# A change to a kernel

A Trainium2 kernel in raw Bass. Each change is traced through the code before it is run; then its result is given, and at the end why.

## The inputs

From the reference program:

~~~python
kernel_name = 'mk_seq_postln_d1_jaxref_r8_6560d0'
~~~

The reference program's inputs, by name, type and shape:

~~~text
L0_attn_x: float32 [8, 1024, 128]
L0_attn_in_proj_w: float32 [128, 772]
L0_attn_conv_w: float32 [4, 512]
L0_attn_conv_b: float32 [512]
L0_attn_norm_w: float32 [256]
L0_attn_out_proj_w: float32 [256, 128]
L0_attn_dt_bias: float32 [4]
L0_attn_A_log: float32 [4]
L0_attn_D: float32 [4]
L0_ffn_router_w: float32 [128, 14]
L0_ffn_rms_w: float32 [14, 128]
L0_ffn_w1: float32 [14, 128, 256]
L0_ffn_w2: float32 [14, 256, 128]
L0_ffn_rms_w_s: float32 [2, 128]
L0_ffn_w1_s: float32 [2, 128, 256]
L0_ffn_w2_s: float32 [2, 256, 128]
~~~

## The kernel

This version passes the check below. Parts that the changes do not touch are left out, as marked.

~~~python
from contextlib import ExitStack
import concourse.bass as bass
from concourse import mybir
F32 = mybir.dt.float32
F32R = mybir.dt.float32r
BF16 = mybir.dt.bfloat16
I32 = mybir.dt.int32
U32 = mybir.dt.uint32
ET = mybir.EngineType
ALU = mybir.AluOpType
ACT = mybir.ActivationFunctionType
AX = mybir.AxisListType
P = 128
BANK = 512
TAPS = 4
TOP_K = 2
LN_EPS = 1e-5
RMS_EPS = 1.1920929e-07
GATE_EPS = 1e-9
A_FLOOR = -200.0
LOG1P_TERMS = 8
AHEAD = 5
HALO_AT = 2
LAG = 16
COMPUTE_SEMAPHORES = (
    "consts", "halo", "state_kept", "xend", "g_rs", "rstd", "row_targets",
    "consts_cast", "w_out_scaled", "rate_negated", "dt_raw_added", "dt_step", "conv", "running", "state",
    "mix", "y_carried", "y_sum", "skip_diag", "gated", "residual", "ln_stats", "shift",
    "logits", "top", "hot", "rows_taken", "shared_added", "w1_scaled", "early_total", "early_table", "table", "slots_turned", "w1_picked",
    "routed_out", "gate", "routed_added",
    "rate", "dt_exp", "chunk_decays", "step_decay", "rows_copied", "xbc_raw", "xbc_silu", "z_silu", "xdt", "g_squares", "bt",
    "gT_copied", "x1", "x2", "xn", "xnT_copied", "hidden_silu", "routed_silu", "gate_exp", "second_scaled",
    "dt_raw", "chunk_sums", "rows_turned", "xbc", "z", "token_major", "gram", "state_add", "y_out", "gT",
    "out_proj", "xnT", "router_out", "rank", "hidden", "down", "slotsT", "routed_hidden", "routed_down",
)
class Once:
    def __init__(self, engine, semaphores):
        self.engine, self.semaphores, self.had = engine, semaphores, {}
    def wait_ge(self, name, value):
        if value > self.had.get(name, 0):
            self.had[name] = value
            self.engine.wait_ge(self.semaphores[name], value)
class BankOrder:
    def __init__(self, banks, uses):
        self.banks, self.uses = banks, uses
        self.place = {use: n for n, use in enumerate(uses)}
    def bank(self, *use):
        return self.banks[self.place[use] % len(self.banks)]
    def before(self, *use):
        n = self.place[use] - len(self.banks)
        return self.uses[n] if n >= 0 else None
def mamba_moe(nc, xT_d, x_d, w_in_d, conv_w_d, conv_b_d, norm_w_d, w_out_d, dt_bias_d, a_log_d,
              d_skip_d, router_d, rms_w_d, w1_d, w2_d, out_d):
    D = xT_d.shape[0]
    TOK = xT_d.shape[1]
    NB = 8
    NC = TOK // P
    CPB = NC // NB
    NT = NC // 4
    TPB = NT // NB
    NH = dt_bias_d.shape[1]
    DI = norm_w_d.shape[1] * P
    HD = DI // NH
    NBLK = conv_b_d.shape[1]
    NE = w1_d.shape[1] // (2 * P)
    NR = router_d.shape[1]
    HB = 2
    NSH = (NE - NR) * HB
    W = 4 * P
    W_IN = w_in_d.shape[1]
    REGION = TOK + P
    SLOT_TILES = (TOP_K * TOK + NR * (P - 1)) // P
    GROUPS = -(-SLOT_TILES // 4)
    NOWHERE = TOP_K * TOK
    ROW = D + 1
    FIRST, LAST = -AHEAD, NC + LAG + 4
    STEPS = ((0, CPB), (CPB, 2 * CPB), (2 * CPB, NC))
    DT_CHAIN = 18
    TURNS = (STEPS[0], STEPS[1], (2 * CPB, 5 * CPB), (5 * CPB, NC))
    GATE_STEPS = 13
    EARLY_EXPERTS, EARLY_ROWS, EARLY_STEPS = 20, 23, 25
    TABLE_EXPERTS, TABLE_ROWS = 27, 34
    NA, NM = 8, 12
    EARLY = (TOP_K * NA * 4 * P - NR * (P - 1)) // P // 8 * 8
    EARLY_GROUPS = EARLY // 4
    LAST_A, LAST_M = (((TOP_K * n * 4 * P + NR * (P - 1)) // P - 1) // 4 for n in (NA, NM))
    ROUTED_AT = [NC + 2, *range(NC + 3, NC + 13, 2), *range(NC + 13, LAST)]
    FILL_AT = EARLY_GROUPS - 2
    TAIL_FROM = LAST_A + 5
    TAIL_BESIDE = min(NM, GROUPS - TAIL_FROM)
    assert TAIL_FROM + NA >= LAST_M + 5
    DT_PARTS = {-3: STEPS[1], **{i - 1: (c0, c0 + 8) for i, c0 in enumerate(reversed(range(*STEPS[2], 8)))}}
    STEPS_FROM = {-2: 1, max(DT_PARTS) + 1: 2}
    DECAYS_AT = {-2: 0, 1: 1, 11: 2}
    dispatched = nc.dram_tensor("dispatched", [(NR + 1) * REGION, D + 1], F32, kind="Internal").ap()
    decay_rows = nc.dram_tensor("decay_rows", [NC * NH, P], F32, kind="Internal").ap()
    returned = nc.dram_tensor("returned", [TOP_K * TOK, D], F32, kind="Internal").ap()
    def at(i, lo, n):
        return 0 <= i - lo < n
    def due(i, n):
        t = (i - n) // 4
        return t if (i - n) % 4 == 0 and 0 <= t < NT else None
    def steps_range(c):
        return 0 if c < STEPS[0][1] else 1 if c < STEPS[1][1] else 2
    def kept_upto(c):
        return c + 1 - (c // CPB + 1)
    def shared_units(i):
        return [i - LAG] if 0 <= i - LAG < NC + 4 else []
    def conv_unit(i, ahead):
        u = i + ahead
        return u if 0 <= u < NT * NBLK else None
    def slot_tiles(gr):
        return range(4 * gr, min(4 * gr + 4, SLOT_TILES))
    def pairs_of(gr):
        return range(2 * gr, (slot_tiles(gr)[-1] // 2) + 1)
    def tiles_upto(gr, ring):
        return 4 * (gr // ring) + len(slot_tiles(gr))
    def routed_step(i):
        return ROUTED_AT.index(i) if i in ROUTED_AT else None
    GROUPS_IN_LOOP = len(ROUTED_AT) - 2
    def tail_step(gr):
        return gr - TAIL_FROM if 0 <= gr - TAIL_FROM < TAIL_BESIDE else None
    TAIL_SETS = [(t, t + 2) for t in range(0, NT - 2, 2)] + [(NT - 2, NT - 1), (NT - 1, NT)]
    def turns_of(group):
        return [n for n, (c0, c1) in enumerate(TURNS) if STEPS[group][0] <= c0 < STEPS[group][1]]
    act_uses, dve_uses = [], []
    for i in range(FIRST, LAST):
        if i in DECAYS_AT:
            act_uses += [("turn", n) for n in turns_of(DECAYS_AT[i])]
            act_uses += [("sums", 3 * DECAYS_AT[i] + n) for n in range(3)]
        if at(i, 1, NC):
            act_uses.append(("z", i - 1))
# ... lines 133 to 162 left out
    with ExitStack() as ctx:
        def sb(name, shape, dt=F32):
            return ctx.enter_context(nc.sbuf_tensor(name, shape, dt))
        xT = sb("xT", [P, TOK])
        x = sb("x", [P, NC, D])
        w_in = sb("w_in", [P, w_in_d.shape[1]])
# ... lines 169 to 177 left out
        rms_w = sb("rms_w", [P, NE])
        w1_shared = sb("w1_shared", [P, NE - NR, HB * P])
        w2_shared = sb("w2_shared", [P, NE - NR, HB, D])
        ident = sb("ident", [P, P])
        ident_heads = sb("ident_heads", [P, NH, P])
# ... lines 183 to 208 left out
        def xbcT(t, k):
            if k < DI // P:
                return x_third[:, k] if t % 3 == 2 else xbcT_area[:, t % 3, k]
            return xbcT_area[:, t % 2, k]
        w2_routed = xbcT_area[:].rearrange("p n k i -> p (n k i)")[:, 0:NR * HB * D].rearrange("p (e f) -> p e f", e=NR)
# ... lines 214 to 234 left out
        filler = sb("filler", [P, ROW])
        xnT = [xT[:, t * W:(t + 1) * W] for t in range(NT)]
        logits = sb("logits", [P, NC, NR])
        top_v = sb("top_v", [P, NC, 8])
# ... lines 239 to 250 left out
        NHID = 2 * NSH - 1
        hid = [sb(f"hid{i}", [P, W]) for i in range(NHID)]
        dt_raw, dt_s, dt_p, dt_q = (hid[i][:, 0:NC * NH].rearrange("p (c h) -> p c h", h=NH) for i in range(4))
        banks = [ctx.enter_context(nc.psum_tensor(f"bank{i}", [P, BANK], F32)) for i in range(8)]
        act_ring, dve_ring = BankOrder(banks[0:3], act_uses), BankOrder(banks[3:6], dve_uses)
        proj_bank, down_bank = banks[6], banks[7]
        def carver(area):
            at = [0]
            def carve(n):
                at[0] += n
                return area[:, at[0] - n:at[0]]
            return carve, at
        slots_in = [sb(f"slots_in{i}", [P, 4, ROW]) for i in range(7)]
        carve, used = carver(xT[:])
        slots_out = [carve(W) for _ in range(3)]
        slotsT = [carve(W) for _ in range(3)]
        w1_now = [carve(HB * P) for _ in range(8)]
        gexp = carve(NC * NR).rearrange("p (c r) -> p c r", c=NC)
        AREA_UNITS = 4 * -(-used[0] // W)
        carve, _ = carver(raw[:].rearrange("p k i -> p (k i)"))
        hidden_r = [carve(W) for _ in range(4)]
        carve, _ = carver(xT[:, 12 * W:16 * W])
        picked = [[carve(W) for _ in range(TOP_K)] for _ in range(2)] + [[hid[2 * i + k][:] for k in range(TOP_K)] for i in range(3)]
        picked = [[a.rearrange("p (c d) -> p c d", c=4) for a in pair] for pair in picked]
        fill_row = sb("fill_row", [P, NR], I32)
        count_i = sb("count_i", [P, 2 * NR], I32)
        TPE, TP = EARLY // 8, -(-(SLOT_TILES - EARLY) // 8)
# ... lines 278 to 292 left out
        before = carve(3 * NR * NR).rearrange("p (s a b) -> p s a b", s=3, a=NR)
# ... lines 294 to 300 left out
        is_in = carve(24 * NR)[0:TP, :].rearrange("p (n r) -> p n r", r=3 * NR)
        span = CPB * P
        small_params = (
            ("dt_bias", dt_bias[:], dt_bias_d), ("a_log", a_log[:], a_log_d), ("d_skip", d_skip[:], d_skip_d),
            ("conv_w", conv_w[:], conv_w_d), ("conv_b", conv_b[:], conv_b_d), ("norm_w", norm_w[:], norm_w_d),
            ("w_out", w_out[:], w_out_d), ("router", router[:, 0:NR], router_d), ("rms_w", rms_w[:], rms_w_d))
        dma_semaphores = (
            [f"{n}_loaded" for n, _, _ in small_params] + [f"xT{b}_loaded" for b in range(NB)]
            + [f"x{b}_loaded" for b in range(NB)] + ["w_in_loaded", "w1_loaded", "w2_loaded", "w1r_loaded", "w2r_loaded",
               "filler_region", "filled", "dispatched0", "dispatched1", "stored", "decay_rows"]
            + [f"decay{b}_loaded" for b in range(len(decay_all))]
            + [f"slots_in{b}" for b in range(len(slots_in))] + [f"returned{b}" for b in range(len(slots_out))]
            + [f"picked{b}" for b in range(len(picked))])
        S = {n: ctx.enter_context(nc.semaphore(n)) for n in (*COMPUTE_SEMAPHORES, *dma_semaphores)}
        block = ctx.enter_context(nc.Block())
        N_CONSTS = 20
        flat = lambda ap: ap.rearrange("p h i -> p (h i)")
        heads = lambda ap: ap.rearrange("p (h e) -> p h e", h=NH)
        per_head = lambda s: s.unsqueeze(2).to_broadcast([P, NH, HD])
        w1_v = w1_d.rearrange("p (e f) -> p e f", e=NE)
        w2_v = w2_d.rearrange("p (e k f) -> p e k f", e=NE, k=HB)
        def released(use):
            kind, n = use
            return {
                "sums": ("chunk_decays", n + 1), "turn": ("rows_copied", n + 1), "z": ("z_silu", n + 1),
                "xb": ("bt", n + 1), "xbc": ("xbc_raw", 2 * n + 2), "gT": ("gT_copied", n + 1), "hidden": ("hidden_silu", n + 1),
                "xnT": ("xnT_copied", n + 1), "routed": ("routed_silu", n + 1),
                "router": ("logits", n + 1), "rank": ("rows_taken", 6 * n + 2), "out": ("y_sum", kept_upto(n)) if n % CPB else ("gated", n + 1),
                "slotsT": ("slots_turned", n + 1), "down": ("routed_out", n + 1),
                "gram": ("state", n - 1) if n >= 2 else ("mix", n + 1),
            }[kind]
        def regs_of(engine, table, n, width, hi):
            _, vals = nc.values_load_multi_w_load_instructions(
                table[n // 8:n // 8 + 1, 0:width], engines=(engine,), min_val=0, max_val=hi,
                skip_runtime_bounds_check_because="worked out from counts")
            return vals
        def experts_of(on, engine, gr):
            if gr < EARLY_GROUPS:
                on.wait_ge("early_table", EARLY_EXPERTS)
                return regs_of(engine, expert_early, 4 * gr, 8, NR - 1)
            on.wait_ge("table", TABLE_EXPERTS)
            return regs_of(engine, expert_late, 4 * gr - EARLY, 8, NR - 1)
        def xbc_free(on, t, k):
            t -= 3 if k < DI // P else 2
            if t >= 0:
                on.wait_ge("y_out" if k != 2 else "gram", 4 * t + 4)
                if k < 3:
                    on.wait_ge("token_major", 4 * t + 4)
        @block.sync
        def sync_program(e):
            on = Once(e, S)
            e.dma_start(w_in[:], w_in_d).then_inc(S["w_in_loaded"], 16)
            e.dma_start(xT[:, 0:span], xT_d[:, 0:span]).then_inc(S["xT0_loaded"], 16)
            for b in range(NB):
                if b:
                    e.dma_start(xT[:, b * span:(b + 1) * span], xT_d[:, b * span:(b + 1) * span]).then_inc(S[f"xT{b}_loaded"], 16)
                e.dma_start(x[:, b * CPB:(b + 1) * CPB, :], x_d[:, b * CPB:(b + 1) * CPB, :]).then_inc(S[f"x{b}_loaded"], 16)
                if b == 1:
                    e.dma_start(w1_shared[:], w1_v[:, NR:]).then_inc(S["w1_loaded"], 16)
                    e.dma_start(w2_shared[:], w2_v[:, NR:]).then_inc(S["w2_loaded"], 16)
            on.wait_ge("consts", N_CONSTS)
            e.dma_start(dispatched[NR * REGION:NR * REGION + P, :], filler[:]).then_inc(S["filler_region"], 16)
            def rows_out(n):
                c0, c1 = TURNS[n]
                on.wait_ge("rows_copied", n + 1)
                e.dma_start(decay_rows[c0 * NH:c1 * NH, :], decay_turned[0:(c1 - c0) * NH, n, :]).then_inc(S["decay_rows"], 16)
            for c in range(NC):
                for n in range(len(TURNS)):
                    if c == max(0, TURNS[n][0] - 2):
                        rows_out(n)
                b = c % len(decay_all)
                on.wait_ge("decay_rows", 16 * (1 + max(n for n in range(len(TURNS)) if TURNS[n][0] <= c)))
                on.wait_ge("running", c + 1 - len(decay_all))
                src = decay_rows[c * NH:(c + 1) * NH, :].unsqueeze(0).to_broadcast([P, NH, P])
                e.dma_start(decay_all[b], src).then_inc(S[f"decay{b}_loaded"], 16)
            def pick(m):
                b = m % len(picked)
                on.wait_ge("routed_added", 5 * (m - len(picked) + 1))
                for k in range(TOP_K):
                    src = returned[k * TOK + m * W:k * TOK + (m + 1) * W, :].rearrange("(c p) d -> p c d", p=P)
                    e.dma_start(picked[b][k], src).then_inc(S[f"picked{b}"], 16)
            def store(u):
                on.wait_ge("x2", 4 * (u + 1))
                e.dma_start(out_d[:, 4 * u:4 * u + 4, :], x[:, 4 * u:4 * u + 4, :]).then_inc(S["stored"], 16)
            def all_returned(upto_group):
                for b in range(len(slots_out)):
                    on.wait_ge(f"returned{b}", 16 * sum(len(slot_tiles(gr)) for gr in range(b, upto_group, len(slots_out))))
            picks_beside = min(NM, GROUPS - len(slots_in) - LAST_A)
            assert LAST_A + NA >= LAST_M
            on.wait_ge("dispatched0", NA // 2 * 8 * 16)
            on.wait_ge("dispatched1", NA // 2 * 8 * 16)
            on.wait_ge("early_table", EARLY_ROWS)
            for gr in range(GROUPS):
                if gr == 1:
                    on.wait_ge("mix", NC)
                    e.dma_start(w1_routed, w1_v[:, 0:NR]).then_inc(S["w1r_loaded"], 16)
                if gr == 2:
                    on.wait_ge("y_out", NC)
                    e.dma_start(w2_routed, w2_d[:, 0:NR * HB * D].rearrange("p (e f) -> p e f", e=NR)).then_inc(S["w2r_loaded"], 16)
                if gr == FILL_AT:
                    on.wait_ge("filler_region", 16)
# ... lines 402 to 415 left out
                if gr % 2 == 0:
                    first_rows = regs_of(ET.SP, row_early, 4 * gr, 8, NR * REGION) if gr < EARLY_GROUPS else regs_of(ET.SP, row_late, 4 * gr - EARLY, 8, NR * REGION)
                for n in range(len(slot_tiles(gr))):
                    e.dma_start(slots_in[b][:, n, :], dispatched[bass.ds(first_rows[4 * (gr % 2) + n], P), :]).then_inc(S[f"slots_in{b}"], 16)
# ... lines 420 to 439 left out
        def pool_program(e):
            on = Once(e, S)
            def const(made):
                made.then_inc(S["consts"])
# ... lines 444 to 464 left out
            def power(dst, src, mul, add, signal, made):
                e.tensor_scalar(dst, src, mul, add, ALU.mult, ALU.add).then_inc(S[signal])
                on.wait_ge(signal, made + 1)
                e.tensor_tensor(dst, dst, neg_half[:, 0:src.shape[1]], ALU.pow).then_inc(S[signal])
            def halos(t, k, taps):
                on.wait_ge("conv", taps)
                two = slice(k, k + 2)
                if t % TPB == 0:
                    e.memset(raw[:, two, 0:TAPS - 1], 0.0).then_inc(S["halo"])
                else:
                    e.tensor_copy(raw[:, two, 0:TAPS - 1], raw[:, two, W:W + TAPS - 1]).then_inc(S["halo"])
            def scale_x(c):
                h = c % 2
                on.wait_ge("xdt", NH * c + NH)
                on.wait_ge("chunk_decays", 3 * steps_range(c) + 3)
                on.wait_ge("state_add", c - 1)
                e.tensor_tensor(xend[h][:].rearrange("p (n s e) -> p n s e", s=2, e=HD), xdt[c % len(xdt)][:].rearrange("p n (s e) -> p n s e", e=HD)[:, :, 0:3:2, :],
                                outof[:, c, :].rearrange("p (n s) -> p n s", s=2).unsqueeze(3).to_broadcast([P, DI // P, 2, HD]), ALU.mult).then_inc(S["xend"])
            def return_rows(gr):
                b, sb_ = gr % len(slots_out), gr % len(slots_in)
                on.wait_ge("routed_out", gr + 1)
                on.wait_ge(f"slots_in{sb_}", 16 * tiles_upto(gr, len(slots_in)))
                for n in range(len(slot_tiles(gr))):
                    e.indirect_dma_start(returned, bass.IndirectOffsetOnAxis(ap=slots_in[sb_][:, n, D:ROW].bitcast(U32), axis=0),
                                         slots_out[b][:, n * P:(n + 1) * P], None, bounds_check=NOWHERE - 1,
                                         oob_is_err=False).then_inc(S[f"returned{b}"], 16)
            def last_scales(s):
                for n, (t0, t1) in enumerate(TAIL_SETS):
                    if t1 == s + 1:
                        on.wait_ge("ln_stats", 8 * (NT + s) + 8)
                        on.wait_ge("shift", NT)
                        of = rstd[:, t0:t1, 0, :]
                        e.tensor_scalar(of, mv[:, 4 * t0:4 * t1, 1].rearrange("p (t c) -> p t c", c=4), 1.0, LN_EPS, ALU.mult, ALU.add).then_inc(S["rstd"])
                        on.wait_ge("rstd", 3 * NT + 2 * n + 1)
                        e.tensor_tensor(of, of, neg_half[:, 0:4 * (t1 - t0)].rearrange("p (t c) -> p t c", c=4), ALU.pow).then_inc(S["rstd"])
            halos(0, 0, 0)
            halos(0, 2, 0)
            for i in range(FIRST, LAST):
# ... lines 503 to 526 left out
                c = i - 2
                if at(i, 2, NC) and c % CPB:
                    on.wait_ge("state", c)
                    on.wait_ge("chunk_decays", 3 * steps_range(c) + 3)
                    e.tensor_tensor(heads(state_kept[:]), heads(state[(c - 1) % 2][:]), per_head(whole[:, c, :]), ALU.mult).then_inc(S["state_kept"])
                if at(i, 1, NC):
                    scale_x(i - 1)
                for n in range(4):
                    t = due(i, 17 + n)
                    if t is not None:
                        per = 4 if t == NT - 1 else 2
                        for m in range(n * per, min((n + 1) * per, 8)):
                            k, c4 = divmod(m, 4)
                            on.wait_ge("rows_taken", 6 * t + 6)
                            on.wait_ge("xn", 5 * t + 5)
                            on.wait_ge("row_targets", t + 1)
                            e.indirect_dma_start(dispatched, bass.IndirectOffsetOnAxis(ap=row_u[t % 2][:, m:m + 1], axis=0),
                                                 rows[t % 3][:, k, c4, :], None).then_inc(S[f"dispatched{t % 2}"], 16)
                n = routed_step(i)
                if n is not None and n >= 2:
                    return_rows(n - 2)
            for gr in range(GROUPS_IN_LOOP, GROUPS):
                return_rows(gr)
                s = tail_step(gr)
                if s is not None:
                    last_scales(s)
            for s in range(TAIL_BESIDE, NT):
                last_scales(s)
        @block.tensor
        def tensor_program(e):
            on = Once(e, S)
            def act_bank(*use):
                if (was := act_ring.before(*use)) is not None:
                    on.wait_ge(*released(was))
                return act_ring.bank(*use)
            def dve_bank(*use):
                if (was := dve_ring.before(*use)) is not None:
                    on.wait_ge(*released(was))
                    if was[0] == "gram" and was[1] < NC:
                        on.wait_ge("mix", was[1] + 1)
                return dve_ring.bank(*use)
            def dt_raws(c0, c1):
                on.wait_ge("w_in_loaded", 16)
                on.wait_ge("dt_raw_added", steps_range(c0))
                for c in reversed(range(c0, c1)):
                    on.wait_ge(f"xT{c // CPB}_loaded", 16)
                    e.matmul(down_bank[:, c * NH:c * NH + P], xT[:, c * P:(c + 1) * P], w_in[:, W_IN - P:], start=True, stop=True).then_inc(S["dt_raw"])
            def chunk_sums(group):
                c0, c1 = STEPS[group]
                on.wait_ge("dt_step", DT_CHAIN * (group + 1))
                on.wait_ge("consts", N_CONSTS)
                for n in turns_of(group):
                    t0, t1 = TURNS[n]
                    on.wait_ge("step_decay", group + 1)
                    bank = act_bank("turn", n)
                    e.transpose(bank[0:(t1 - t0) * NH, 0:P], step_decay[:, t0:t1, :].rearrange("p c h -> p (c h)"), ident[:]).then_inc(S["rows_turned"])
                for n, lhs in enumerate((upto, beyond, ones)):
                    bank = act_bank("sums", 3 * group + n)
                    e.matmul(bank[:, 0:(c1 - c0) * NH], lhs[:], a_log_step[:, c0:c1, :].rearrange("p c h -> p (c h)"),
                             start=True, stop=True).then_inc(S["chunk_sums"])
            def turn_slots(gr):
                b = gr % len(slots_in)
                on.wait_ge(f"slots_in{b}", 16 * tiles_upto(gr, len(slots_in)))
                bank = dve_bank("slotsT", gr)
                for n in range(len(slot_tiles(gr))):
                    tr = e.transpose(bank[:, n * P:(n + 1) * P], slots_in[b][:, n, 0:D], ident[:])
                tr.then_inc(S["slotsT"])
            def routed_hidden(n2):
                bank = act_bank("routed", n2)
                for n in range(2 * n2, min(2 * n2 + 2, SLOT_TILES)):
                    gr, b = n // 4, n % len(w1_now)
                    on.wait_ge("w1_picked", n + 1)
                    on.wait_ge("slots_turned", gr + 1)
                    for k in range(HB):
                        off = (n % 2 * HB + k) * P
                        mm = e.matmul(bank[:, off:off + P], w1_now[b][:, k * P:(k + 1) * P], slotsT[gr % len(slotsT)][:, n % 4 * P:(n % 4 + 1) * P], start=True, stop=True)
                mm.then_inc(S["routed_hidden"])
            experts = []
            def routed_group(gr):
# ... lines 606 to 622 left out
                mm.then_inc(S["routed_down"])
            dt_raws(*STEPS[0])
            for i in range(FIRST, LAST):
                if i in DECAYS_AT:
                    chunk_sums(DECAYS_AT[i])
                c = i - 1
                if at(i, 1, NC):
                    on.wait_ge(f"xT{c // CPB}_loaded", 16)
                    bank = act_bank("z", c)
                    e.matmul(bank[:, 0:DI], xT[:, c * P:(c + 1) * P], w_in[:, 0:DI], start=True, stop=True).then_inc(S["z"])
                c = i
                if at(i, 0, NC):
# ... lines 635 to 641 left out
                if u is not None:
                    t, k = divmod(u, NBLK)
                    on.wait_ge("w_in_loaded", 16)
                    on.wait_ge(f"xT{t // TPB}_loaded", 16)
                    bank = act_bank("xbc", u)
                    e.matmul(bank[:], w_in[:, DI + k * P:DI + (k + 1) * P], xT[:, t * W:(t + 1) * W], start=True, stop=True).then_inc(S["xbc"])
                c = i - 4
                if at(i, 4, NC):
# ... lines 650 to 654 left out
                for u in shared_units(i):
                    if u >= 4:
                        t, c4 = divmod(u - 4, 4)
                        on.wait_ge("hidden_silu", 4 * t + 4)
                        on.wait_ge("w2_loaded", 16)
                        on.wait_ge("shared_added", t)
                        on.wait_ge("dt_raw_added", 3)
                        for n in range(NSH):
                            e_no, k = divmod(n, HB)
                            mm = e.matmul(down_bank[:, c4 * P:(c4 + 1) * P], hid[(4 * t + n) % NHID][:, c4 * P:(c4 + 1) * P], w2_shared[:, e_no, k, :],
                                          start=(n == 0), stop=(n == NSH - 1))
                        mm.then_inc(S["down"])
                    if u < NC:
# ... lines 668 to 671 left out
                        bank = act_bank("hidden", u)
                        e.matmul(bank[:], w1_shared[:, e_no, k * P:(k + 1) * P], xnT[t], start=True, stop=True).then_inc(S["hidden"])
                c = i - 5
                if at(i, 5, NC):
                    on.wait_ge("gT_copied", c + 1)
                    on.wait_ge("w_out_scaled", DI // P)
                    on.wait_ge("residual", 4 * (c // 4))
                    for k in range(DI // P):
                        mm = e.matmul(proj_bank[:, c % 4 * D:(c % 4 + 1) * D], gT[c % 2][:, k, :], w_out[:, k, :], start=(k == 0), stop=(k == DI // P - 1))
                    mm.then_inc(S["out_proj"])
                t = due(i, 12)
                if t is not None:
                    on.wait_ge("xn", 5 * t + 4)
                    bank = act_bank("xnT", t)
                    for k in range(4):
                        tr = e.transpose(bank[:, k * P:(k + 1) * P], rows[t % 3][:, 0, k, 0:D], ident[:])
                    tr.then_inc(S["xnT"])
                t = due(i, 13)
                if t is not None:
                    on.wait_ge("xnT_copied", t + 1)
                    on.wait_ge("router_loaded", 16)
                    bank = dve_bank("router", t)
                    for k in range(4):
                        mm = e.matmul(bank[:, k * P:(k + 1) * P], xnT[t][:, k * P:(k + 1) * P], router[:], start=True, stop=True)
                    mm.then_inc(S["router_out"])
                t = due(i, 15)
                if t is not None:
                    ch, n5 = chosen[t % 2], 5 * NR
                    on.wait_ge("hot", 3 * t + 3)
                    bank = dve_bank("rank", t)
                    e.matmul(bank[:, 0:n5], before_b[:], ch[:].rearrange("p c r -> p (c r)"), start=True, stop=False, skip_group_check=True)
                    for c in range(4):
                        mm = e.matmul(bank[:, (c + 1) * NR:n5].rearrange("p (n r) -> p n r", r=NR), ones_b[:],
                                      ch[:, c:c + 1, :].to_broadcast([P, 4 - c, NR]), start=False, stop=(c == 3), skip_group_check=True)
                    mm.then_inc(S["rank"])
                if i in DT_PARTS:
                    dt_raws(*DT_PARTS[i])
                if at(i, 0, NC + 2):
                    bank = dve_bank("gram", i)
                    c, cs = i, i - 2
                    if c < NC:
                        t, off = c // 4, (c % 4) * P
                        on.wait_ge("xbc_silu", NBLK * t + 4)
                        e.matmul(bank[:, DI:DI + P], xbcT(t, 2)[:, off:off + P], xbcT(t, 3)[:, off:off + P], start=True, stop=True).then_inc(S["gram"])
                    if cs >= 0:
                        on.wait_ge("xend", cs + 1)
                        e.matmul(bank[:, 0:DI], bt[cs % len(bt)][:], xend[cs % 2][:], start=True, stop=True).then_inc(S["state_add"])
                c = i - 2
                if at(i, 2, NC):
                    t, off, h = c // 4, (c % 4) * P, c % 2
                    on.wait_ge("mix", c + 1)
                    on.wait_ge("xdt", NH * c + NH)
                    bank = dve_bank("out", c)
                    on.wait_ge("skip_diag", NH)
                    for n in range(DI // P):
                        e.matmul(bank[:, n * P:(n + 1) * P], xbcT(t, n)[:, off:off + P], skip_diag[:, n, :], start=(n == 0), stop=False, skip_group_check=True)
                    for k in range(NH):
                        n, zero_first = divmod(k, 2)
                        mm = e.matmul(bank[:, n * P:(n + 1) * P], mix[h][:, k, :], xdt[c % len(xdt)][:, n, zero_first * HD:zero_first * HD + P],
                                      start=False, stop=True, skip_group_check=True)
                    if c % CPB:
                        on.wait_ge("state", c)
                        mm = e.matmul(bank[:, DI:2 * DI], xbcT(t, 3)[:, off:off + P], state[(c - 1) % 2][:], start=False, stop=True, skip_group_check=True)
                    mm.then_inc(S["y_out"])
                n = routed_step(i)
                if n == 0:
                    for gr in range(2):
# ... lines 739 to 747 left out
        def scalar_program(e):
            on = Once(e, S)
            for n, dst, src in small_params:
                e.dma_start(dst, src).then_inc(S[f"{n}_loaded"], 16)
            on.wait_ge("a_log_loaded", 16)
            e.activation(a_rate[:], a_log[:], ACT.Exp).then_inc(S["rate"])
            def dt_exp(group):
                c0, c1 = STEPS[group]
                on.wait_ge("dt_step", DT_CHAIN * group + 1)
                e.activation(dt_s[:, c0:c1, :], dt_q[:, c0:c1, :], ACT.Exp).then_inc(S["dt_exp"])
            def chunk_decays(group):
                c0, c1 = STEPS[group]
                on.wait_ge("dt_step", DT_CHAIN * (group + 1))
                e.activation(step_decay[:, c0:c1, :], a_log_step[:, c0:c1, :], ACT.Exp).then_inc(S["step_decay"])
                on.wait_ge("consts", N_CONSTS)
                for n in turns_of(group):
                    t0, t1 = TURNS[n]
                    on.wait_ge("rows_turned", n + 1)
                    e.activation(decay_turned[0:(t1 - t0) * NH, n, 1:P], act_ring.bank("turn", n)[0:(t1 - t0) * NH, 1:P], ACT.Copy).then_inc(S["rows_copied"])
                for n, dst in enumerate((into, outof, whole)):
                    on.wait_ge("chunk_sums", 3 * group + n + 1)
                    e.activation(dst[:, c0:c1, :].rearrange("p c h -> p (c h)"), act_ring.bank("sums", 3 * group + n)[:, 0:(c1 - c0) * NH],
                                 ACT.Exp).then_inc(S["chunk_decays"])
            def normalise(t, signal):
                for c in range(4):
                    e.activation(x[:, 4 * t + c, :], x[:, 4 * t + c, :], ACT.Identity, scale=rstd[:, t, 0, c:c + 1], bias=shift[:, t, 0, c:c + 1]).then_inc(S[signal])
            def routed_silu(gr):
                on.wait_ge("early_table", EARLY_STEPS)
                for n2 in pairs_of(gr):
                    on.wait_ge("routed_hidden", n2 + 1)
                    was = n2 - len(hidden_r)
                    if was >= 0:
                        on.wait_ge("routed_down", was // 2 + 1)
                    cols = slice(0, min(2, SLOT_TILES - 2 * n2) * HB * P)
                    e.activation(hidden_r[n2 % len(hidden_r)][:, cols], act_ring.bank("routed", n2)[:, cols], ACT.Silu).then_inc(S["routed_silu"])
            def by_token(s):
                scaled = (s,) if s < NM else (NM, NM + 1) if s == NM else (s + 1,)
                for m in scaled:
                    if m < NT:
                        b = m % len(picked)
                        on.wait_ge(f"picked{b}", 32 * (m // len(picked) + 1))
                        on.wait_ge("gate", GATE_STEPS)
                        for c in range(4):
                            e.activation(picked[b][1][:, c, :], picked[b][1][:, c, :], ACT.Copy, scale=pick_v[:, 4 * m + c, 1:2]).then_inc(S["second_scaled"])
                if 0 <= s - 2 < NT:
                    on.wait_ge("shift", NT + s - 1)
                    normalise(s - 2, "x2")
            dt_exp(0)
            for i in range(FIRST, LAST):
                if i in DECAYS_AT:
                    chunk_decays(DECAYS_AT[i])
                if i in STEPS_FROM:
                    dt_exp(STEPS_FROM[i])
# ... lines 801 to 806 left out
                if at(i, 0, NC):
                    on.wait_ge("token_major", c + 1)
                    on.wait_ge("dt_step", DT_CHAIN * (steps_range(c) + 1))
                    on.wait_ge("consts", N_CONSTS)
                    on.wait_ge("y_out", c + 1 - len(xdt))
# ... lines 812 to 867 left out
                if n is not None and n >= 1:
                    routed_silu(n - 1)
            for gr in range(GROUPS_IN_LOOP, GROUPS):
                if gr == GROUPS_IN_LOOP:
                    on.wait_ge("gate", 6)
                    e.activation(gexp[:], gexp[:], ACT.Exp).then_inc(S["gate_exp"])
                    e.activation(pick_v[:], pick_v[:], ACT.Exp).then_inc(S["gate_exp"])
                if gr + 1 < GROUPS:
                    routed_silu(gr + 1)
                s = tail_step(gr)
                if s is not None:
                    by_token(s)
            for s in range(TAIL_BESIDE, NT + 3):
                by_token(s)
        @block.vector
        def vector_program(e):
            on = Once(e, S)
            on.wait_ge("consts", N_CONSTS)
            e.tensor_copy(ones_b[:], ones[:]).then_inc(S["consts_cast"])
            e.tensor_scalar(next_row[0][:], expert_no, float(REGION), None, ALU.mult).then_inc(S["consts_cast"])
            on.wait_ge("d_skip_loaded", 16)
            for h in range(NH):
                half = slice(h * HD % P, h * HD % P + HD)
                e.tensor_scalar(skip_diag[half, h * HD // P, :], ident[half, :], d_skip[half, h:h + 1], None, ALU.mult).then_inc(S["skip_diag"])
            on.wait_ge("rate", 1)
            e.tensor_scalar(a_rate[:], a_rate[:], -1.0, None, ALU.mult).then_inc(S["rate_negated"])
            def steps_of(group):
                c0, c1 = STEPS[group]
                cut = slice(c0, c1)
                on.wait_ge("dt_bias_loaded", 16)
                on.wait_ge("dt_raw", c1)
                from_bank = down_bank[:, c0 * NH + P - NH:c1 * NH + P - NH].rearrange("p (c h) -> p c h", h=NH)
                e.tensor_tensor(dt_raw[:, cut, :], from_bank, dt_bias[:].unsqueeze(1).to_broadcast([P, c1 - c0, NH]), ALU.add).then_inc(S["dt_raw_added"])
                v, s, p, q, t = (a[:, cut, :] for a in (dt_raw, dt_s, dt_p, dt_q, dt))
                al = a_log_step[:, cut, :]
                rates = a_rate[:].unsqueeze(1).to_broadcast([P, c1 - c0, NH])
                n = DT_CHAIN * group
                on.wait_ge("dt_raw_added", group + 1)
                e.scalar_tensor_tensor(q, v, -1.0, v, ALU.mult, ALU.min).then_inc(S["dt_step"])
                yield
                on.wait_ge("dt_exp", group + 1)
                e.tensor_scalar(q, s, 2.0, None, ALU.add).then_inc(S["dt_step"])
                yield
                on.wait_ge("dt_step", n + 2)
                e.reciprocal(q, q).then_inc(S["dt_step"])
                yield
                on.wait_ge("dt_step", n + 3)
                e.tensor_tensor(s, s, q, ALU.mult).then_inc(S["dt_step"])
                yield
                on.wait_ge("dt_step", n + 4)
                e.tensor_tensor(q, s, s, ALU.mult).then_inc(S["dt_step"])
                yield
                on.wait_ge("dt_step", n + 5)
                e.tensor_scalar(p, q, 1.0 / (2 * LOG1P_TERMS + 1), None, ALU.mult).then_inc(S["dt_step"])
                yield
                for k in range(LOG1P_TERMS - 1, 0, -1):
                    on.wait_ge("dt_step", n + 6 + LOG1P_TERMS - 1 - k)
                    e.scalar_tensor_tensor(p, p, 1.0 / (2 * k + 1), q, ALU.add, ALU.mult).then_inc(S["dt_step"])
                    yield
                n += 5 + LOG1P_TERMS
                on.wait_ge("dt_step", n)
                e.scalar_tensor_tensor(p, p, 1.0, s, ALU.add, ALU.mult).then_inc(S["dt_step"])
                yield
                e.tensor_scalar(v, v, 0.0, None, ALU.max).then_inc(S["dt_step"])
                yield
                on.wait_ge("dt_step", n + 2)
# ... lines 934 to 939 left out
                on.wait_ge("dt_step", n + 4)
                e.tensor_scalar(al, al, A_FLOOR, None, ALU.max).then_inc(S["dt_step"])
                yield
            def ln_stats(t, n):
                for c in range(4 * t, 4 * t + 4):
                    e.bn_stats(bn[:, c, :], x[:, c, :]).then_inc(S["ln_stats"])
                    yield
                for j, c in enumerate(range(4 * t, 4 * t + 4)):
                    on.wait_ge("ln_stats", 8 * n + j + 1)
                    e.bn_aggr(mv[:, c, :], bn[:, c, :]).then_inc(S["ln_stats"])
                    yield
            def ln_shift(t, norms, made):
                on.wait_ge("rstd", made)
                mean = mv[:, 4 * t:4 * t + 4, 0].unsqueeze(1).to_broadcast([P, norms, 4])
                e.scalar_tensor_tensor(shift[:, t, 0:norms], mean, -1.0, rstd[:, t, 0:norms], ALU.mult, ALU.mult).then_inc(S["shift"])
            def conv_taps(u):
                t, k = divmod(u, NBLK)
                r, o = raw[:, k], xbcT(t, k)
                on.wait_ge("xbc_raw", 2 * u + 2)
                on.wait_ge("halo", u // 2 + 1)
                for n in range(TAPS - 1):
                    on.wait_ge("conv", 3 * u + n if n else 0)
                    e.scalar_tensor_tensor(o, r[:, n:n + W], conv_w[:, k, TAPS - 1 - n:TAPS - n], o, ALU.mult, ALU.add).then_inc(S["conv"])
                    yield
            def gram_then_mix(c):
                b = c % len(decay_all)
                on.wait_ge(f"decay{b}_loaded", 16 * (c // len(decay_all) + 1))
                on.wait_ge("mix", c - 1)
                e.tensor_tensor_scan(flat(running[c % 2]), flat(decay_all[b]), flat(ident_heads[:]), 0.0, ALU.mult, ALU.add).then_inc(S["running"])
                yield
                on.wait_ge("gram", c + 1)
                on.wait_ge("running", c + 1)
                on.wait_ge("y_out", c - 1)
                e.tensor_tensor(mix[c % 2][:], running[c % 2], dve_ring.bank("gram", c)[:, DI:DI + P].unsqueeze(1).to_broadcast([P, NH, P]), ALU.mult).then_inc(S["mix"])
                yield
            def next_state(c):
                bank = dve_ring.bank("gram", c + 2)
                on.wait_ge("state_add", c + 1)
                on.wait_ge("y_out", c)
                on.wait_ge("state_kept", kept_upto(c - 1) if c else 0)
                if c % CPB == 0:
                    e.tensor_copy(state[c % 2][:], bank[:, 0:DI]).then_inc(S["state"])
                else:
                    on.wait_ge("state_kept", kept_upto(c))
                    e.tensor_tensor(state[c % 2][:], bank[:, 0:DI], state_kept[:], ALU.add).then_inc(S["state"])
            def gate_y(c):
                bank = dve_ring.bank("out", c)
                on.wait_ge("y_out", c + 1)
                on.wait_ge("gated", c)
                if c % CPB:
                    on.wait_ge("chunk_decays", 3 * steps_range(c) + 3)
                    e.tensor_tensor(heads(y_carried[:]), heads(bank[:, DI:2 * DI]), per_head(into[:, c, :]), ALU.mult).then_inc(S["y_carried"])
                    yield
# ... lines 993 to 998 left out
                on.wait_ge("g_squares", c - 1)
                e.tensor_tensor(g[c % len(g)][:], y_inside[:] if c % CPB else bank[:, 0:DI], zs[c % len(zs)][:], ALU.mult).then_inc(S["gated"])
                yield
            def choose(t):
                c0, cut = 4 * t, slice(4 * t, 4 * t + 4)
                bank = dve_ring.bank("router", t)
                on.wait_ge("router_out", t + 1)
# ... lines 1006 to 1008 left out
                for c in range(4):
                    e.max(top_v[:, c0 + c, :], logits[:, c0 + c, :]).then_inc(S["top"])
                    yield
                for c in range(4):
                    on.wait_ge("top", 9 * t + c + 1)
                    e.max_index(top_i[:, c, :], top_v[:, c0 + c, :], logits[:, c0 + c, :]).then_inc(S["top"])
                    yield
                on.wait_ge("top", 9 * t + 8)
# ... lines 1017 to 1028 left out
            def rows_to_take(t):
# ... lines 1030 to 1034 left out
                if t in (NA, NM):
                    e.tensor_copy(total_a[:] if t == NA else totals[:, 0], now[:]).then_inc(S["early_total"])
                    yield
                e.tensor_tensor(row_of[:], bank[:, 0:4 * NR].rearrange("p (c r) -> p c r", r=NR), now[:].unsqueeze(1).to_broadcast([P, 4, NR]), ALU.add).then_inc(S["rows_taken"])
# ... lines 1039 to 1053 left out
            def tiles_in(dst, rows, n, more, step, sem, made):
                step(e.tensor_scalar(count_i[:, 0:n], rows, float(more), None, ALU.add))
                yield
                on.wait_ge(sem, made + 1)
                step(e.tensor_scalar(count_i[:, 0:n], count_i[:, 0:n], P.bit_length() - 1, None, ALU.arith_shift_right))
                yield
                on.wait_ge(sem, made + 2)
                step(e.tensor_copy(dst, count_i[:, 0:n]))
                yield
            def early_table():
                def step(made):
                    made.then_inc(S["early_table"])
# ... lines 1066 to 1090 left out
                on.wait_ge("early_table", 12)
                step(e.scalar_tensor_tensor(early_of[:], early_of[:], 0.0, full_a, ALU.max, ALU.min))
                yield
                on.wait_ge("early_table", 13)
# ... lines 1095 to 1124 left out
                def step(made):
                    made.then_inc(S["table"])
# ... lines 1127 to 1184 left out
            def in_turn(chains, later, steps=1):
                while chains:
                    chains = [g for g in chains if next(g, g) is not g]
                    for _ in range(steps):
                        next(later, None)
            def run(chain):
                for _ in chain:
                    pass
            def turned(gr):
                on.wait_ge("slotsT", gr + 1)
                if gr >= len(slotsT):
                    on.wait_ge("routed_hidden", 2 * (gr - len(slotsT)) + 2)
                cols = slice(0, len(slot_tiles(gr)) * P)
                e.tensor_copy(slotsT[gr % len(slotsT)][:, cols], dve_ring.bank("slotsT", gr)[:, cols]).then_inc(S["slots_turned"])
            experts = []
            def pick_w1(gr):
                if gr % 2 == 0:
                    experts[:] = experts_of(on, ET.DVE, gr)
                on.wait_ge("w1_scaled", NE)
                for n in slot_tiles(gr):
                    was = n - len(w1_now)
                    if was >= 0:
                        on.wait_ge("routed_hidden", was // 2 + 1)
                    e.tensor_copy(w1_now[n % len(w1_now)], w1_routed[:, bass.ds(experts[n % 8], 1), :].rearrange("p o f -> p (o f)")).then_inc(S["w1_picked"])
            def routed_group(gr):
                if gr + 2 < GROUPS:
                    turned(gr + 2)
                    pick_w1(gr + 2)
                on.wait_ge("routed_down", gr + 1)
                b = gr % len(slots_out)
                if gr >= len(slots_out):
                    on.wait_ge(f"returned{b}", 64 * (gr // len(slots_out)))
                cols = slice(0, len(slot_tiles(gr)) * P)
                e.tensor_copy(slots_out[b][:, cols], dve_ring.bank("down", gr)[:, cols]).then_inc(S["routed_out"])
            def gates_before():
                best = top_v[:, :, 0:1]
                e.tensor_tensor(rms_of[:], rstd[:, :, 0, :], rstd[:, :, 1, :], ALU.mult).then_inc(S["gate"])
                e.tensor_tensor(gexp[:], logits[:], best.to_broadcast([P, NC, NR]), ALU.subtract).then_inc(S["gate"])
                e.tensor_tensor(pick_v[:], top_v[:, :, 0:TOP_K], best.to_broadcast([P, NC, TOP_K]), ALU.subtract).then_inc(S["gate"])
                on.wait_ge("gate", 3)
                e.tensor_tensor(rms_of[:], rms_of[:], spread[:, :, 1, :], ALU.mult).then_inc(S["gate"])
                rms_by_chunk = rms_of[:].rearrange("p t c -> p (t c)").unsqueeze(2)
                on.wait_ge("gate", 4)
                e.tensor_tensor(gexp[:], gexp[:], rms_by_chunk.to_broadcast([P, NC, NR]), ALU.mult).then_inc(S["gate"])
                e.tensor_tensor(pick_v[:], pick_v[:], rms_by_chunk.to_broadcast([P, NC, TOP_K]), ALU.mult).then_inc(S["gate"])
# ... lines 1230 to 1244 left out
            def by_token(t):
                if t < NT:
# ... lines 1247 to 1257 left out
                    run(ln_stats(t, NT + t))
                for n, (t0, t1) in enumerate(TAIL_SETS):
                    if t1 == t:
                        for u in range(t0, t1):
# ... lines 1262 to 1264 left out
            for i in range(FIRST, LAST):
# ... lines 1266 to 1277 left out
                if i == 8:
                    on.wait_ge("w1_loaded", 16)
                    on.wait_ge("rms_w_loaded", 16)
                    for n in range(NE - NR):
                        e.tensor_scalar(w1_shared[:, n], w1_shared[:, n], rms_w[:, NR + n:NR + n + 1], None, ALU.mult).then_inc(S["w1_scaled"])
                if at(i, 3, NC):
                    next_state(i - 3)
# ... lines 1285 to 1299 left out
                if t is not None:
                    on.wait_ge("out_proj", 4 * t + 4)
                    on.wait_ge("g_rs", 2 * t + 2)
                    on.wait_ge(f"x{4 * t // CPB}_loaded", 16)
                    for n in range(4):
                        c = 4 * t + n
# ... lines 1306 to 1341 left out
def kernel(**inputs):
# ... lines 1343 to 1350 left out
    def channels(v, n=P):
        return np.moveaxis(v.reshape(*v.shape[:-1], -1, n), -1, 0)
    def rows(v):
        return np.broadcast_to(v[None], (P, *v.shape))
# ... lines 1355 to 1375 left out
    args = [nc.dram_tensor(n + "_dram", v.shape, F32, kind="ExternalInput").ap() for n, v in arrays.items()]
    out = nc.dram_tensor("out_dram", (P, chunks, d), F32, kind="ExternalOutput").ap()
# ... lines 1378 to 1382 left out
~~~

## The check

Each version is built for the chip and then run in the instruction-level simulator with its race detector on. The run must end, and the outputs must be finite and agree with the reference within bounds. A version can fail by a data race, a semaphore race, a deadlock, NaN or inf, wrong values, a read of memory that it has not written, or a refusal by the build. The simulator fills memory that was never written with NaN and refuses most reads of bytes that still belong to an earlier tile.

## Change 1, to the kernel above

~~~diff
--- before.py
+++ after.py
@@ -89,9 +89,9 @@
     TAIL_FROM = LAST_A + 5
     TAIL_BESIDE = min(NM, GROUPS - TAIL_FROM)
     assert TAIL_FROM + NA >= LAST_M + 5
-    DT_PARTS = {-3: STEPS[1], **{i - 1: (c0, c0 + 8) for i, c0 in enumerate(reversed(range(*STEPS[2], 8)))}}
+    DT_PARTS = {-3: (STEPS[1], (NC - 8, NC)), **{i - 1: ((c0, c0 + 8),) for i, c0 in enumerate(reversed(range(STEPS[2][0], NC - 8, 8)))}}
     STEPS_FROM = {-2: 1, max(DT_PARTS) + 1: 2}
-    DECAYS_AT = {-2: 0, 1: 1, 11: 2}
+    DECAYS_AT = {-2: 0, max(DT_PARTS): 1, 11: 2}
     dispatched = nc.dram_tensor("dispatched", [(NR + 1) * REGION, D + 1], F32, kind="Internal").ap()
     decay_rows = nc.dram_tensor("decay_rows", [NC * NH, P], F32, kind="Internal").ap()
     returned = nc.dram_tensor("returned", [TOP_K * TOK, D], F32, kind="Internal").ap()
@@ -351,13 +351,11 @@
             on = Once(e, S)
             e.dma_start(w_in[:], w_in_d).then_inc(S["w_in_loaded"], 16)
             e.dma_start(xT[:, 0:span], xT_d[:, 0:span]).then_inc(S["xT0_loaded"], 16)
-            for b in range(NB):
-                if b:
-                    e.dma_start(xT[:, b * span:(b + 1) * span], xT_d[:, b * span:(b + 1) * span]).then_inc(S[f"xT{b}_loaded"], 16)
-                e.dma_start(x[:, b * CPB:(b + 1) * CPB, :], x_d[:, b * CPB:(b + 1) * CPB, :]).then_inc(S[f"x{b}_loaded"], 16)
-                if b == 1:
-                    e.dma_start(w1_shared[:], w1_v[:, NR:]).then_inc(S["w1_loaded"], 16)
-                    e.dma_start(w2_shared[:], w2_v[:, NR:]).then_inc(S["w2_loaded"], 16)
+            for b in (1, *reversed(range(2, NB))):
+                e.dma_start(xT[:, b * span:(b + 1) * span], xT_d[:, b * span:(b + 1) * span]).then_inc(S[f"xT{b}_loaded"], 16)
+            e.dma_start(x[:, 0:CPB, :], x_d[:, 0:CPB, :]).then_inc(S["x0_loaded"], 16)
+            e.dma_start(w1_shared[:], w1_v[:, NR:]).then_inc(S["w1_loaded"], 16)
+            e.dma_start(w2_shared[:], w2_v[:, NR:]).then_inc(S["w2_loaded"], 16)
             on.wait_ge("consts", N_CONSTS)
             e.dma_start(dispatched[NR * REGION:NR * REGION + P, :], filler[:]).then_inc(S["filler_region"], 16)
             def rows_out(n):
@@ -368,6 +366,8 @@
                 for n in range(len(TURNS)):
                     if c == max(0, TURNS[n][0] - 2):
                         rows_out(n)
+                if c in range(2, NB + 1):
+                    e.dma_start(x[:, (c - 1) * CPB:c * CPB, :], x_d[:, (c - 1) * CPB:c * CPB, :]).then_inc(S[f"x{c - 1}_loaded"], 16)
                 b = c % len(decay_all)
                 on.wait_ge("decay_rows", 16 * (1 + max(n for n in range(len(TURNS)) if TURNS[n][0] <= c)))
                 on.wait_ge("running", c + 1 - len(decay_all))
@@ -567,7 +567,8 @@
                 return dve_ring.bank(*use)
             def dt_raws(c0, c1):
                 on.wait_ge("w_in_loaded", 16)
-                on.wait_ge("dt_raw_added", steps_range(c0))
+                if NH * c0 < NH * STEPS[1][1] - NH + P:
+                    on.wait_ge("dt_raw_added", steps_range(c0))
                 for c in reversed(range(c0, c1)):
                     on.wait_ge(f"xT{c // CPB}_loaded", 16)
                     e.matmul(down_bank[:, c * NH:c * NH + P], xT[:, c * P:(c + 1) * P], w_in[:, W_IN - P:], start=True, stop=True).then_inc(S["dt_raw"])
@@ -704,8 +705,8 @@
                         mm = e.matmul(bank[:, (c + 1) * NR:n5].rearrange("p (n r) -> p n r", r=NR), ones_b[:],
                                       ch[:, c:c + 1, :].to_broadcast([P, 4 - c, NR]), start=False, stop=(c == 3), skip_group_check=True)
                     mm.then_inc(S["rank"])
-                if i in DT_PARTS:
-                    dt_raws(*DT_PARTS[i])
+                for part in DT_PARTS.get(i, ()):
+                    dt_raws(*part)
                 if at(i, 0, NC + 2):
                     bank = dve_bank("gram", i)
                     c, cs = i, i - 2
~~~

### Trace

1. Hunks in order.
 - Constants: DT_PARTS values become tuples of ranges, and the top range joins the i = -3 entry. STEPS_FROM's last key follows `max(DT_PARTS)`. DECAYS_AT moves group 1. Touched: `down_bank`, `dt_raw`, the `act_ring` order.
 - Sync start: xT1, then xT7 down to xT2, then x0, w1, w2. The other x loads leave this place.
 - Sync chunk loop: x1 to x7 are loaded at c = 2 to 8.
 - `dt_raws`: the wait on `dt_raw_added` becomes conditional.
 - PE loop: iterates over the parts of the entry.

2. Sizes. `xT[:, 12 * W:16 * W]` and NM = 12 fit NT = 16, so NC = 64, CPB = 8 and TPB = 2. A turn of 24 chunks must fit 128 partitions (`(t1 - t0) * NH`), and the out bank holds two halves (`bank[:, 0:DI]` and `bank[:, DI:2 * DI]`) in 512 columns; NH = 4, DI = 256, NBLK = 4 fit. STEPS = (0,8), (8,16), (16,64).

3. DT_PARTS by hand. The entry -3 is ((8,16),(56,64)). `range(16, 56, 8)` reversed gives 48, 40, 32, 24, 16 at i = -1, 0, 1, 2, 3. Every chunk 0 to 63 is made once: 8 + 8 + 8 + 40 = 64 increments of `dt_raw`. `max` is 3, so STEPS_FROM = {-2: 1, 4: 2} and DECAYS_AT = {-2: 0, 3: 1, 11: 2}. The keys are distinct.

4. Does the new part count break `on.wait_ge("dt_raw", c1)`? Group 1 waits for 16: PE issues (0,8), then (8,16), then (56,64), and the Trainium skill states that matmuls complete in program order. Values 1 to 16 are thus exactly groups 0 and 1. Group 2 waits for 64, which means all. One engine increments, so the threshold is unambiguous.

5. Do the early top parts overwrite results not yet read? Chunk c writes columns 4c to 4c+128, and the useful four are 4c+124 to 4c+128. Group 1's `from_bank` is columns 156 to 188. The condition `NH * c0 < NH * STEPS[1][1] - NH + P` is 4·c0 < 188.
 - c0 = 56: 224, no wait; lowest column written is 224.
 - c0 = 48: 192, no wait; lowest column is 192.
 - c0 = 40: 160 < 188, waits for `dt_raw_added` 2; later parts keep that via `Once`.
 - c0 = 8: 32 < 188, waits for 1, protecting group 0's columns 124 to 156.
 Descending order still holds within each part and across group 2's parts, so each useful quad of a higher chunk there lies beyond all later writes. The top column is 63·4+128 = 380, within 512. `start=True` clears bits but not data, and each matmul stands alone. No byte overlap remains.

6. Is there still a PSUM bank conflict? DVE's group 1 `tensor_tensor` reads `down_bank` 156 to 188 after `dt_raw` 16, while PE may write 224 to 380 (later 192 to 348) in the same bank. Nothing orders these now. The Trainium skill says different columns of the same bank and quadrant collide on the chip. Does the check count disjoint columns? The unchanged gram bank helps decide: PE signals `gram` on `bank[:, DI:DI + P]`, then writes `bank[:, 0:DI]` after waiting only for `xend`, while `gram_then_mix(c)` reads columns DI to DI+P on `gram` c+1. For c = 5 the state_add of chunk 3 needs xend 4, which Pool makes without mix(5). So a PE write and a DVE read on disjoint columns of one bank are unordered in a version that passed this check. That is direct evidence about the detector rather than a guarantee for silicon; a residual risk stays.

7. Deadlock from PE waiting for xT7 at i = -3? Sync issues xT1, xT7 to xT2, x0, w1, w2 before its first wait, `consts`. Every xT load therefore goes out unconditionally. PE is only delayed. The chain of group 1 on DVE needs `dt_raw` 16, made before xT7 is required.

8. Moving decays of group 1 from i = 1 to i = 3. `act_uses` is built from the same DECAYS_AT, at the top of the iteration, as PE's `chunk_sums` and ACT's `chunk_decays`. All three shift together. PE's new uses ("turn", 1) and ("sums", 3 to 5) wait for releases by uses of iteration 2 (z, xb, xbc), all made by ACT (`z_silu`, `bt`, `xbc_raw`); ACT's lines 812 to 867 are left out. The i = 11 entry makes the same demand with even more uses around it. `dt_step` 36 is now needed two iterations later than before, a looser demand.

9. Are the group 1 decays ready for their readers? `scale_x(8)` runs at Pool i = 9 and waits `chunk_decays` 6. `rows_out(1)` comes at sync c = 6 and waits `rows_copied` 2, from ACT i = 3. By then sync has issued decay broadcasts 0 to 5, subject to `running`, enough for mix up to chunk 3 or 4. No cycle shows; DVE's scheduling lines 1266 to 1277 are left out.

10. Group 2 starts at i = 4 instead of 5. PE's last part (16,24) is at the end of i = 3, so `dt_raw` 64 is one iteration earlier too; the relation part-then-start keeps its distance. ACT's `dt_exp(2)` waits `dt_step` 37, DVE's first step of group 2. Group 1 must have finished its 18 steps on DVE: PE's old demand at i = 1 for 36 makes that likely. The `hid` views used as scratch are freed earlier, not later. The shared down matmul still waits `dt_raw_added` 3.

11. The x loads. `c in range(2, NB + 1)` is 2 to 8, slices (c-1)·8 to c·8, semaphores x1 to x7: each once, with x0 issued before. DVE's residual waits `x{4 * t // CPB}_loaded`; x1 is first needed for t = 2, chunk 8. Sync reaches c = 2 after decay 1 is issued, needing `running` of at most 2 - len(decay_all). x7 at c = 8 needs `rows_copied` 2 and `running` of at most 8 - len(decay_all), far before chunk 56. `bn_stats`, `normalise` and `store` all follow the residual, so a late load cannot overwrite computed values. Whether `x_third` shares bytes with x is declared in a left-out line; its name and shape belong to xbcT, and nothing printed ties it to x.

12. The w1 and w2 loads keep their semaphores; DVE waits `w1_loaded` at i = 8 and PE `w2_loaded`. xT is rewritten as xnT only much later, after its dt reads, which are now earlier. No new operand shape arises.

13. Weighing. Counts, column ranges and load waits all close on printed lines. The riskiest new access is PE's write of chunks 48 to 63 beside DVE's group 1 read of `down_bank`: bytes are kept apart by the 188-column condition, and the bank-level question leans to acceptance through the gram and state_add pair. The second risk is unseen DVE scheduling. The forecast is a pass, with a data race as the chief alternative.

Verdict before the run: it passes the check (chance of passing: 80 in 100).

### Result

The version failed with a data race.

~~~text
PsumBankConflict: PSUM bank conflict (core 0): DVE READ(bank7) and the earlier PE WRITE(bank7) both use PSUM bank 7, partitions 0-31, and nothing orders them: the earlier instruction is PE instruction #27 and engine DVE is only synchronized with PE instructions through #19.
Prior Instruction I-3044 :  PE Matmult out=[dt.float32@bank7_set+224:[[512, 128], [1, 128]]] in=[dt.float32@w_in_set+644:[[772, 128], [1, 128]], dt.float32@xT_set+7168:[[8192, 128], [1, 128]]] start_tensor_calc=True stop_tensor_calc=True tile_size=(128, 128) tile_position=(0, 0)  update:S[dt_raw]++1
Current Instruction I-10958 : DVE TensorTensor wait:S[dt_raw]>=16 out=[dt.float32@hid0_set+32:[[512, 128], [1, 32]]] in=[dt.float32@bank7_set+156:[[512, 128], [1, 32]], dt.float32@dt_bias_set:[[4, 128], [0, 8], [1, 4]]] op=AluOpType.add  update:S[dt_raw_added]++1
~~~

## Trying a fix

Step 6 names it: PE's chunk 56 write at column 224 of bank 7 is unordered with DVE's read from 156, which waits only for `dt_raw` 16. The repair restores the wait for `dt_raw_added` and puts parts 56 and 48 both at i = -1, where that wait already passed.

~~~diff
--- before.py
+++ after.py
@@ -90,5 +90,5 @@
     TAIL_BESIDE = min(NM, GROUPS - TAIL_FROM)
     assert TAIL_FROM + NA >= LAST_M + 5
-    DT_PARTS = {-3: (STEPS[1], (NC - 8, NC)), **{i - 1: ((c0, c0 + 8),) for i, c0 in enumerate(reversed(range(STEPS[2][0], NC - 8, 8)))}}
+    DT_PARTS = {-3: (STEPS[1],), -1: ((NC - 8, NC), (NC - 16, NC - 8)), **{i: ((c0, c0 + 8),) for i, c0 in enumerate(reversed(range(STEPS[2][0], NC - 16, 8)))}}
     STEPS_FROM = {-2: 1, max(DT_PARTS) + 1: 2}
     DECAYS_AT = {-2: 0, max(DT_PARTS): 1, 11: 2}
@@ -568,6 +568,5 @@
             def dt_raws(c0, c1):
                 on.wait_ge("w_in_loaded", 16)
-                if NH * c0 < NH * STEPS[1][1] - NH + P:
-                    on.wait_ge("dt_raw_added", steps_range(c0))
+                on.wait_ge("dt_raw_added", steps_range(c0))
                 for c in reversed(range(c0, c1)):
                     on.wait_ge(f"xT{c // CPB}_loaded", 16)
~~~

Every part from chunk 16 up now follows group 1's read, and group 2's read still follows all 64 increments. Parts 40, 32, 24 and 16 fall at i = 0 to 3, so the keys of STEPS_FROM and DECAYS_AT stay as changed. The wait at i = -1 is the one that passed before. The remaining risk is a second fault in the moved decays, the earlier group 2 or the late x loads, whose consumers are partly in left-out lines. Chance of passing: 82 in 100.

The patched version passed the check.

The run confirms that the kernel passes with `dt_raw_added` 2 ahead of all parts from chunk 16 up. The patch cures the fault, though it was not run on a chip. It gives up the top part at i = -3; the last part at i = 3, the moved decays and the load order stay. Part 48 skipped the same wait and is mended too. No run tested the two hunks apart.

## Why change 1 failed

The rule that decides is that of the Trainium skill: two engines may not access one PSUM bank and quadrant at once, even at disjoint columns.

Before the change, `on.wait_ge("dt_raw_added", steps_range(c0))` asked for 2 ahead of every part from chunk 16 up, so group 1's read was over first. The new test on columns skips it at c0 = 56 and at c0 = 48, since 224 and 192 are not below 188.

A chip is harmed too if the accesses overlap: the skill reports `PSUM_COLLISION`, status 1004 and wrong data for a colliding read.

The trace in hindsight. Step 6 found the exact pair and cited the rule, then dismissed it through an analogy: "a PE write and a DVE read on disjoint columns of one bank are unordered in a version that passed this check". That is false.

For c = 5, `gram_then_mix` also has `on.wait_ge("y_out", c - 1)`, so it waits for `y_out` 4. PE makes that with the out matmuls of chunk 3 at i = 5, issued after the state_add of chunk 3 in the same iteration. The mix read therefore follows that write, and the pair is ordered. The step listed only the `gram` wait.

Step 5's column arithmetic is right but answers only whether bytes overlap. Step 13 rested on the false pair.

Step 8 is also wrong in one detail that did not decide the run. The ring of `act_ring` has three banks and group 1 adds four uses, so ("sums", 5) reuses the bank of ("turn", 1) and waits for `rows_copied` 2, not for a use of iteration 2.

To carry over. When a change replaces a PSUM wait by a test on columns, check order per bank and quadrant between engines. Before citing an unordered pair in passing code as precedent, list every wait of the reader and of the writer, and what each implies by the program order of the engine that it waits for.
